# A change to a kernel

A Trainium2 kernel in raw Bass. Each change is traced through the code before it is run; then its result is given, and at the end why.

## The inputs

From the reference program:

~~~python
kernel_name = 'mk_adaln_d1_jaxref_r4_f38356'
_drawn_inputs = setup_inputs
def setup_inputs(seed: int=0):
    np.random.seed(seed)
    _w = jnp.asarray
    def _L0_attn_setup():
        import jax, jax.numpy as jnp
        import numpy as np
        HEADS = 16
        DIM_HEAD = 64
        SCALE = DIM_HEAD ** (-0.5)
        key = jax.random.key(seed)
        k1, k2, k3 = jax.random.split(key, 3)
        B, N, D = (4, 1024, 256)
        inner = HEADS * DIM_HEAD
        x = jax.random.normal(k1, (B, N, D), dtype=jnp.float32)
        w_qkv = jax.random.normal(k2, (D, 3 * inner), dtype=jnp.float32) * D ** (-0.5)
        w_out = jax.random.normal(k3, (inner, D), dtype=jnp.float32) * inner ** (-0.5)
        b_out = jnp.zeros((D,), dtype=jnp.float32)
        return {'x': x, 'w_qkv': w_qkv, 'w_out': w_out, 'b_out': b_out}
    _L0_attn_in = _L0_attn_setup()
    def _L0_ffn_setup():
        import jax, jax.numpy as jnp
        import numpy as np
        B, S, F, E, K = (4, 256, 256, 8, 2)
        H = 4 * F
        key = jax.random.key(seed)
        ks = jax.random.split(key, 7)
        def xavier(k, shape):
            fan_in, fan_out = (shape[-2], shape[-1])
            scale = jnp.sqrt(6.0 / (fan_in + fan_out))
            return jax.random.uniform(k, shape, jnp.float32, -scale, scale)
        return {'x': jax.random.normal(ks[0], (B, S, F), jnp.float32), 'Wg': xavier(ks[1], (F, E)), 'bg': jnp.zeros((E,), jnp.float32), 'W1': xavier(ks[2], (E, F, H)), 'b1': jnp.zeros((E, H), jnp.float32), 'W2': xavier(ks[3], (E, H, F)), 'b2': jnp.zeros((E, F), jnp.float32)}
    _L0_ffn_in = _L0_ffn_setup()
    _L0_c = _w((lambda *s: np.random.randn(*s).astype(np.float32) * 0.05)(1, 256))
    _L0_wmod = _w((lambda *s: np.random.randn(*s).astype(np.float32) * 0.05)(256, 6 * 256) * 256 ** (-0.5))
    _d = {'L0_attn_x': _L0_attn_in['x'], 'L0_attn_w_qkv': _L0_attn_in['w_qkv'], 'L0_attn_w_out': _L0_attn_in['w_out'], 'L0_attn_b_out': _L0_attn_in['b_out'], 'L0_ffn_Wg': _L0_ffn_in['Wg'], 'L0_ffn_bg': _L0_ffn_in['bg'], 'L0_ffn_W1': _L0_ffn_in['W1'], 'L0_ffn_b1': _L0_ffn_in['b1'], 'L0_ffn_W2': _L0_ffn_in['W2'], 'L0_ffn_b2': _L0_ffn_in['b2'], 'L0_c': _L0_c, 'L0_wmod': _L0_wmod}
    _x0 = _d['L0_attn_x']
    _d['L0_attn_x'] = jax.random.normal(jax.random.fold_in(jax.random.key(seed), 1), (1, 4096, 256), dtype=_x0.dtype)
    del _x0
    return _d
def setup_inputs(seed=0):
    import zlib
    import numpy as np
    out = dict(_drawn_inputs(seed))
    spreads = {'L0_attn_b_out': (0.0, 0.32),
     'L0_ffn_bg': (0.0, 0.504),
     'L0_ffn_b1': (0.0, 0.512),
     'L0_ffn_b2': (0.0, 0.417)}
    factors = {}
    for name, (base, spread) in spreads.items():
        noise = np.random.default_rng([zlib.crc32(name.encode()), seed]).standard_normal(out[name].shape)
        drawn = base * np.exp(spread * noise) if base else spread * noise
        out[name] = jnp.asarray(drawn.astype(out[name].dtype))
    for name, factor in factors.items():
        out[name] = (out[name] * factor).astype(out[name].dtype)
    return out
~~~

## The kernel

This version passes the check below. Parts that the changes do not touch are left out, as marked.

~~~python
from contextlib import ExitStack
import concourse.bass as bass
from concourse import mybir
F32 = mybir.dt.float32
F32R = mybir.dt.float32r
BF16 = mybir.dt.bfloat16
I32 = mybir.dt.int32
ALU = mybir.AluOpType
ACT = mybir.ActivationFunctionType
AX = mybir.AxisListType.X
P = 128
N = 4096
D = 256
C = D // P
HD = 1024
J = HD // P
DH = 64
TILES = N // P
ST = 4
SBN = TILES // ST
STOK = ST * P
E = 8
FH = 1024
M = FH // P
GT = 16
GROUPS = TILES // GT
PAIRS = TILES // 2
CH = 4
# ... lines 29 to 40 stand in the diff
def bc(ap, axis, shape):
    return ap.unsqueeze(axis).to_broadcast(shape)
class Link:
    def __init__(self, eng, sem):
        self.eng, self.sem, self.base, self.n = eng, sem, 0, 0
    def link(self, ins):
        self.n += 1
        ins.then_inc(self.sem, 1)
        self.eng.wait_ge(self.sem, self.base + self.n)
    def link_apart(self, ins, turn):
        self.link(ins)
        self.eng.sem_inc(turn, 1)
# ... lines 53 to 58 left out
        self.base = self.eng.snap(self.reg, min_val=0, max_val=60000)
# ... lines 60 to 62 left out
def adaln_block(nc, x, w_qkv, w_out, b_out, Wg, bg, W1, b1, W2, b2, cvec, wmod, out):
    ctx = ExitStack()
    with ctx:
        def sb(name, shape, dt, stack=ctx, side=None):
            return stack.enter_context(nc.sbuf_tensor(name, shape, dt, side=side))
        def sem(name):
            return ctx.enter_context(nc.semaphore(name))
        ps = ctx.enter_context(nc.psum_tensor("ps", [P, 8, 512], F32))
        ident = sb("ident", [P, P], F32)
        before_bf = sb("before_bf", [P, P], BF16)
        ones_bf = sb("ones_bf", [P, P], BF16)
# ... lines 74 to 85 stand in the diff
        silu_b = sb("silu_b", [P, C, P], F32)
        modc = sb("modc", [P, 4, C], F32)
# ... lines 88 to 96 left out
        counts_f = sb("counts_f", [P, E], F32)
        counts = sb("counts", [P, E], I32)
        blocks = sb("blocks", [P, E], I32)
# ... lines 100 to 107 left out
        a_stack = ExitStack()
        ctx_acc = sb("ctx_acc", [P, J, P], F32, a_stack)
        wvT = sb("wvT", [P, J, D], F32, a_stack)
        gate_raw, gate_s, gate_m = (wvT[:, 2 * i:2 * i + 2, :] for i in range(3))
        wout_sb = sb("wout_sb", [P, J, D], F32, a_stack)
# ... lines 113 to 118 stand in the diff
        ln_i = sb("ln_i", [P, TILES], I32, a_stack)
        ln_t = sb("ln_t", [P, TILES], F32, a_stack)
        ln_r = sb("ln_r", [P, TILES], F32, a_stack)
# ... lines 122 to 129 stand in the diff
        k_blk = sb("k_blk", [P, J], F32, a_stack)
        k_new = sb("k_new", [P, 2, J], F32, a_stack)
# ... lines 132 to 136 left out
        q_n = sb("q_n", [P, 2, ST, HD], F32, a_stack)
# ... lines 138 to 144 left out
        w1_raw = sb("w1_raw", [P, C, FH], F32, b_stack)
        w2_raw = sb("w2_raw", [P, M, D], F32, b_stack)
# ... lines 147 to 156 stand in the diff
        bn_v = sb("bn_v", [P, TILES], F32, bb_stack)
        bn_i = sb("bn_i", [P, TILES], I32, bb_stack)
# ... lines 159 to 175 left out
        spot_hi = sb("spot_hi", [P, GROUPS, 2, GT], F32, bb_stack)
        spot_lo = sb("spot_lo", [P, GROUPS, 2, GT], F32, bb_stack)
# ... lines 178 to 183 stand in the diff
        c_stack = ExitStack()
        w1_hi.append(sb("w1_hi1", [P, C, FH], F32R, c_stack))
# ... lines 186 to 200 left out
        s_wq = sem("s_wq")
        s_wk = sem("s_wk")
# ... lines 203 to 208 stand in the diff
        s_silu = sem("s_silu")
# ... lines 210 to 218 left out
        s_x = [sem(f"s_xin{i}") for i in range(SBN)]
        s_kev = sem("s_kev")
# ... lines 221 to 223 left out
        s_xt = sem("s_xt")
        s_hhi = sem("s_hhi")
        s_hlo = sem("s_hlo")
# ... lines 227 to 229 left out
        s_al = sem("s_al")
        s_kT = sem("s_kT")
        s_ctx = sem("s_ctx")
        s_acc = sem("s_acc")
        s_q = sem("s_q")
        s_qs = sem("s_qs")
        s_qe = sem("s_qe")
# ... lines 237 to 242 stand in the diff
        s_foldr = sem("s_foldr")
        s_at = sem("s_at")
        s_x1 = sem("s_x1")
        s_xo = [sem(f"s_xo{i}") for i in range(CHUNKS)]
# ... lines 247 to 257 left out
        s_rk = sem("s_rk")
# ... lines 259 to 265 stand in the diff
        s_idxr = sem("s_idxr")
# ... lines 267 to 269 left out
        s_counts = sem("s_counts")
        s_pad = sem("s_pad")
        s_b2 = sem("s_b2")
        s_wraw = sem("s_wraw")
# ... lines 274 to 295 left out
        TWO = 2
# ... lines 297 to 307 stand in the diff
        MA, MB, MG = 4, 5, 6
# ... lines 309 to 311 left out
        def xt_bank(s, c):
            return (TR, CX)[c] if s == 1 else c
# ... lines 314 to 319 stand in the diff
        def experts(eng, reg, body):
            def one(e, par, last):
                nb = eng.value_load(blocks[0:1, bass.ds(e, 1)], min_val=MINB, max_val=MAXB)
# ... lines 323 to 332 left out
        def now(eng, reg):
            return eng.snap(reg, min_val=0, max_val=N // BT * 2 + MINB * E)
# ... lines 335 to 398 left out
        def _(pool):
# ... lines 400 to 402 left out
            pool.affine_select(out=ident[:, :], in_=ident[:, :], compare_op=ALU.not_equal, fill=1.0,
                               base=0, pattern=[[-1, P]], channel_multiplier=1).then_inc(s_const, 1)
            pool.affine_select(out=before_bf[:, :], in_=before_bf[:, :], compare_op=ALU.is_gt, fill=0.0,
                               base=0, pattern=[[1, P]], channel_multiplier=-1).then_inc(s_const, 1)
            pool.memset(ones_bf[:, :], 1.0).then_inc(s_const, 1)
            pool.memset(mean_w[:, :], 1.0 / D).then_inc(s_const, 1)
            pool.iota(lane[:, :], pattern=[[-1, E]], base=E, channel_multiplier=0,
                      allow_small_or_imprecise_dtypes=True).then_inc(s_const, 1)
            pool.iota(list_start[:, :], pattern=[[N, E]], base=0, channel_multiplier=0,
# ... lines 412 to 427 stand in the diff
            def q_norm(s, i):
                pool.wait_ge(s_qr, s * ST + (i + 1))
                after(pool, s_ctx, (s - 1) * J)
                pool.tensor_tensor(q_n[:, s % 2, i, :].rearrange("p (h d) -> p h d", d=DH),
                                   q_exp[:, i % 2, :].rearrange("p (h d) -> p h d", d=DH),
                                   bc(q_rec[:, i % 2, :], 2, [P, 2 * J, DH]), ALU.mult).then_inc(s_qn, 1)
# ... lines 434 to 439 left out
            for s in range(-1, SBN - 1):
# ... lines 441 to 449 left out
                if s >= 1:
# ... lines 451 to 460 stand in the diff
            for i in range(BI):
                pool.dma_start(out[N + i * P:N + (i + 1) * P, :], pad[:, i, 0:D]).then_inc(s_added, 16)
            g = block_counter(pool, "g_pool")
            def gather(col, n):
                pool.wait_ge(s_meta, n + ONE)
                pool.wait_ge(s_bt, n + ONE)
                pool.sem_inc(s_turn_pool, 1)
                pool.tensor_copy(gid[:, :], ids[:, bass.ds(col, BI)]).then_inc(s_gid, 1)
                pool.wait_ge(s_gid, n + 1)
                pool.sem_inc(s_turn_pool, 1)
                for i in range(BI):
                    pool.indirect_dma_start(listed[:, i, :], None, xrows[:, :],
                                            bass.IndirectOffsetOnAxis(ap=gid[:, i:i + 1], axis=0)).then_inc(s_rows, 16)
            def scatter(col, gv):
                pool.wait_ge(s_added, gv * 32 + DMA2)
                pool.sem_inc(s_turn_pool, 1)
                pool.tensor_copy(y_id[:, :], ids[:, bass.ds(col, BI)]).then_inc(s_yid, 1)
                pool.wait_ge(s_yid, gv + 1)
                for i in range(BI):
                    pool.wait_ge(s_y, gv * 2 + (i + 1 + TWO))
                    pool.sem_inc(s_turn_pool, 1)
                    pool.indirect_dma_start(out[:, :], bass.IndirectOffsetOnAxis(ap=y_id[:, i:i + 1], axis=0),
                                            y[:, i, :], None, compute_op=ALU.add).then_inc(s_added, 16)
# ... lines 484 to 497 stand in the diff
            pool.wait_ge(s_added, now(pool, g) * 32 + DMA2)
            pool.sem_inc(s_done, 1)
        @block.scalar
        def _(act):
            act.sem_inc(s_gelu, FOUR)
            def h_hi(s, c):
                act.wait_ge(s_xt, s * C + (c + 1))
                if c == 0 and s >= HB:
                    act.wait_ge(s_kt, (s - HB + 1) * J)
                    act.wait_ge(s_hlo, (s - HB + 1) * C)
                bank = xt_bank(s, c)
                act.activation(h_q[:, s % HB, 0, c, :], ps[:, bank, :], ACT.Identity, bias=modc[:, 0, c:c + 1],
                               scale=modc[:, 1, c:c + 1])
                act.activation(h_all[:, c, s * STOK:(s + 1) * STOK], ps[:, bank, :], ACT.Identity, bias=modc[:, 0, c:c + 1],
                               scale=modc[:, 1, c:c + 1]).then_inc(s_hhi, 1)
# ... lines 513 to 521 left out
            def q_e(s, i):
                act.wait_ge(s_qs, s * ST + (i + 1))
# ... lines 524 to 531 stand in the diff
                after(act, s_kT, n - 1)
                act.activation(k_exp[:, n % 2, :], ps[:, KT + n % 2, :], ACT.Exp, bias=k_new[:, s % 2, j:j + 1]).then_inc(s_ke, 1)
                after(act, s_acc, n - 2 * J + 1)
                act.activation(k_alpha[:, s % 2, j:j + 1], k_new[:, 1 - s % 2, j:j + 1], ACT.Exp, scale=-1.0,
                               bias=k_new[:, s % 2, j:j + 1]).then_inc(s_al, 1)
            act.wait_ge(s_cTc, 1)
            act.activation(silu_t[:, :], silu_c[:, :], ACT.Exp, scale=-1.0).then_inc(s_silu_e, 1)
            norm_x(0)
            act.wait_ge(s_wq, 16)
            for c in range(C):
                act.activation(wqk_hi[:, c, 0:HD], wqk_raw[:, c, 0:HD], ACT.Copy).then_inc(s_whqk, 1)
# ... lines 543 to 546 left out
            for c in range(C):
                act.activation(wqk_hi[:, c, HD:2 * HD], wqk_raw[:, c, HD:2 * HD], ACT.Copy).then_inc(s_whqk, 1)
# ... lines 549 to 551 left out
            for c in range(C):
                h_hi(1, c)
            q_e(0, 2)
# ... lines 555 to 570 stand in the diff
                    act.activation(wvT[:, 4 * half:4 * half + 4, :].rearrange("p j f -> p (j f)"),
                                   ps[:, 2 * half:2 * half + 2, :].rearrange("p b f -> p (b f)"), ACT.Copy).then_inc(s_wvTc, 1)
            k_ev(KN - 1)
            for b in range(4):
                act.wait_ge(s_cw, b + 1)
                act.activation(cw[:, 2 * b:2 * b + 2, :].rearrange("p j d -> p (j d)"), ps[:, b, :], ACT.Copy).then_inc(s_cwc, 1)
            def w_part(par, n):
                if n < 2:
                    act.activation(w1_hi[par][:, n, :], w1_raw[:, n, :], ACT.Copy).then_inc(s_whi, 1)
                else:
                    m = slice((n - 2) * 4, (n - 2) * 4 + 4)
                    act.activation(w2_hi[par][:, m, :], w2_raw[:, m, :], ACT.Copy).then_inc(s_whi, 1)
# ... lines 583 to 586 left out
            def normal(c):
                act.wait_ge(s_ln2, c // GCH + 1)
                act.wait_ge(s_xo[c], 16)
                for t in range(c * CH, (c + 1) * CH):
                    act.activation(x_all[:, t, :], x_all[:, t, :], ACT.Identity, bias=bn_b[:, t:t + 1], scale=bn_r[:, t:t + 1]).then_inc(s_rown, 1)
            def soft(g):
                act.wait_ge(s_lgs, g + 1)
                act.activation(probs[:, :, :], logit[:, :, :], ACT.Exp).then_inc(s_pe, 1)
            def lo_hot(c):
                g, cc = divmod(c, GCH)
                act.wait_ge(s_lohi, g + 1)
                after(act, s_idx, c - GCH + 1)
                n = sum(b not in LO_ON_DVE for b in range(c))
                for k in range(2):
                    for i in range(CH):
                        act.activation(at_lo[:, cc, k, i, :], iota_lo[:, :], ACT.Abs, bias=spot_lo[:, g, k, cc * CH + i:cc * CH + i + 1]).then_inc(s_abs, 1)
                act.wait_ge(s_abs, (n + 1) * 2 * CH)
# ... lines 604 to 626 stand in the diff
                act.wait_ge(s_bt, n + 1 + ONE)
                if not isinstance(n, int):
                    act.wait_ge(s_blo, n)
                    act.sem_inc(s_turn_act, 1)
                for c in range(C):
                    act.activation(xT_full[:, c, :], ps[:, XTB, c * BT:(c + 1) * BT], ACT.Identity,
                                   bias=modc[:, 2, c:c + 1], scale=modc[:, 3, c:c + 1]).then_inc(s_bfull, 1)
            block_full(0)
            def expert(e, par, nb, last):
                def rows_block(prepare):
                    gv = now(act, g)
# ... lines 638 to 665 left out
        def _(dve):
# ... lines 667 to 691 left out
            def q_a(s, i):
                n = s * ST + i
                dve.wait_ge(s_q, n + 1)
                after(dve, s_qn, n - 1)
                b = (i % 2) * 2
                q = ps[:, b:b + 2, :].rearrange("p b (h d) -> p (b h) d", d=DH)
                link(dve.tensor_reduce(q_max[:, i % 2, :], q, AX, ALU.max))
                dve.tensor_tensor(q_exp[:, i % 2, :].rearrange("p (h d) -> p h d", d=DH), q,
                                  bc(q_max[:, i % 2, :], 2, [P, 2 * J, DH]), ALU.subtract).then_inc(s_qs, 1)
            def q_b(s, i):
                dve.wait_ge(s_qe, s * ST + (i + 1))
                link(dve.tensor_reduce(q_sum[:, i % 2, :], q_exp[:, i % 2, :].rearrange("p (h d) -> p h d", d=DH), AX, ALU.add))
                dve.reciprocal(q_rec[:, i % 2, :], q_sum[:, i % 2, :]).then_inc(s_qr, 1)
# ... lines 705 to 753 left out
            def acc(n):
                s, j = divmod(n, J)
                dve.wait_ge(s_ctx, n + 1)
                dve.wait_ge(s_al, n + 1)
                after(dve, s_acc, n - J + 1)
# ... lines 759 to 774 stand in the diff
                    dve.tensor_scalar(gate_s[:, :, :], gate_raw[:, :, :], 0.0, 2.0, ALU.is_ge, ALU.mult)
                    link(dve.tensor_scalar(gate_m[:, :, :], gate_raw[:, :, :], -1.0, None, ALU.mult))
                    link(dve.tensor_tensor(gate_m[:, :, :], gate_m[:, :, :], gate_raw[:, :, :], ALU.max))
# ... lines 778 to 801 stand in the diff
                    last = dve.bn_stats(bn_s[:, t, :], x_all[:, t, :])
                return last
            def residual(q):
                dve.wait_ge(s_at, q + 1)
                dve.tensor_tensor(x_all[:, 2 * q:2 * q + 2, :], ps[:, AT + q % 3, :].rearrange("p (i d) -> p i d", d=D),
                                  x_all[:, 2 * q:2 * q + 2, :], ALU.add).then_inc(s_x1, 2)
# ... lines 808 to 825 stand in the diff
                                       bc(bn_r[:, r], 2, shape), ALU.mult))
                link(dve.tensor_tensor(logit[:, :, :], logit[:, :, :], bc(bg_bc[:, :], 1, shape), ALU.add))
# ... lines 828 to 844 stand in the diff
                link(dve.tensor_reduce(red[:, :], cand[:, :, :], AX, ALU.add))
# ... lines 846 to 851 stand in the diff
                link(dve.tensor_tensor(list_next[:, :], list_next[:, :], ps[:, LG + g, RK0 + GT * E:RK0 + (GT + 1) * E], ALU.add))
                link(dve.tensor_tensor(spot_e[:, :, :, :], bc(spot[:, :, :], 1, [P, 2, GT, E]), pick[:, :, :, :], ALU.mult))
                link(dve.tensor_reduce(spot_k[:, :, :], spot_e[:, :, :, :], AX, ALU.add))
                link(dve.tensor_copy(spot_i[:, :, :], spot_k[:, :, :]))
# ... lines 856 to 861 stand in the diff
                for k in range(2):
# ... lines 863 to 894 stand in the diff
            dve.wait_ge(s_b2, 16)
# ... lines 896 to 905 left out
            def expert(e, par, nb, last_expert):
                def rows_block(prepare):
                    chain.begin()
                    gv = now(dve, g)
# ... lines 910 to 941 left out
        def _(pe):
# ... lines 943 to 955 left out
            def x_T(s):
                pe.wait_ge(s_xn, s + 1)
                if s >= 2:
                    pe.wait_ge(s_qs, (s - 1) * ST + 1)
                for c in range(C):
# ... lines 961 to 981 stand in the diff
            pe.wait_ge(s_cTc, 1)
# ... lines 983 to 1014 left out
            def k_T(n):
                pe.wait_ge(s_ke, n + 1)
                if n == 0:
                    pe.wait_ge(s_hhi, 2 * C)
# ... lines 1019 to 1022 left out
            def c_mm(n):
                s, j = divmod(n, J)
                if j == 0:
                    pe.wait_ge(s_qn, (s + 1) * ST)
# ... lines 1027 to 1045 stand in the diff
                        pe.wait_ge(s_qs, TILES)
                        pe.wait_ge(s_fold_in, 32)
# ... lines 1048 to 1093 left out
            def ranks(g):
                pe.wait_ge(s_ch, g + 1)
                pe.matmul(ps[:, LG + g, RK0:RK0 + (GT + 1) * E], before_bf[:, :], chosen_bf[:, g, :, :], start=True, stop=False)
                for i in range(GT):
                    last = pe.matmul(ps[:, LG + g, RK0 + (i + 1) * E:RK0 + (GT + 1) * E], ones_bf[:, :],
                                     bc(chosen_bf[:, g, i, :], 1, [P, GT - i, E]), start=False, stop=i == GT - 1)
# ... lines 1100 to 1111 stand in the diff
                                         start=c == 0 and k == 0 and i == 0, stop=c == CHUNKS - 1 and k == 1 and i == CH - 1)
                last.then_inc(s_idx, 1)
            for q in range(AHEAD):
                attend(q)
            for q in range(PAIRS):
                rows_T(q)
# ... lines 1118 to 1127 stand in the diff
                pe.wait_ge(s_rows, n * 32 + 32)
                for c in range(C):
# ... lines 1130 to 1133 left out
            def expert(e, par, nb, last_expert):
                pe.wait_ge(s_wlo, e + 1)
                pe.sem_inc(s_turn_pe, 1)
                with pe.Fori(0, nb) as b:
                    gv = now(pe, g)
# ... lines 1139 to 1148 left out
                    def second(i, chunks):
# ... lines 1150 to 1183 left out
~~~

## The check

Each version is built for the chip and then run in the instruction-level simulator with its race detector on. The run must end, and the outputs must be finite and agree with the reference within bounds. A version can fail by a data race, a semaphore race, a deadlock, NaN or inf, wrong values, a read of memory that it has not written, or a refusal by the build. The simulator fills memory that was never written with NaN and refuses most reads of bytes that still belong to an earlier tile. The race detector takes semaphore waits and drains, with what follows from them, as order. Queue order serves between TensorE's matmuls and transposes, except in the row-tile case below; on another engine it does not order a compute instruction's write after an earlier compute instruction's read, whatever the distance. It also counts as data races, when nothing orders them, two engines on one PSUM bank and 32-partition quadrant, reads included; two matmuls from different row tiles of one tiling mode into one bank and quadrant; and two Pool instructions in which different Q7 cores both read or both write the same 16 partitions, the cores being counted from each operand's start partition. A wait on an engine's compute instruction covers its earlier compute instructions. Most reads of SBUF or PSUM bytes last written under another tensor's name are refused, padding included.

## Change 1, to the kernel above

~~~diff
--- before.py
+++ after.py
@@ -29,12 +29,13 @@
 CHUNKS = TILES // CH
 GCH = GT // CH
 HB = 3
+KR = 3
 BT = 256
 BI = BT // P
 COLS = N // P
 ROW = D + E
 MAXB = N // BT
-MINB = 2
+MINB = 3
 EPS = 1e-5
 SCALE = DH ** -0.5
 BIG = 3.0e38
@@ -74,12 +75,7 @@
         lane = sb("lane", [P, E], F32)
         list_start = sb("list_start", [P, E], F32)
         list_next = sb("list_next", [P, E], F32)
-        token_of = sb("token_of", [P, TILES], F32)
         mean_w = sb("mean_w", [P, P], F32)
-        iota_lo = sb("iota_lo", [P, P], F32)
-        iota_neg = sb("iota_neg", [P, P], F32)
-        iota_hi = sb("iota_hi", [P, E * COLS], F32)
-        pad_row = sb("pad_row", [P, E * COLS], F32)
         ids = sb("ids", [P, E * COLS], I32)
         silu_c = sb("silu_c", [P, C], F32)
         silu_t = sb("silu_t", [P, C], F32)
@@ -113,6 +109,7 @@
         wqk_hi = sb("wqk_hi", [P, C, 2 * HD], F32R, a_stack)
         wqk_lo = sb("wqk_lo", [P, C, 2 * HD], F32R, a_stack)
         xn = sb("xn", [P, ST, D], F32, a_stack)
+        ctx_n = xn.rearrange("p t (a e) -> p (t a) e", e=P)
         ln_s = sb("ln_s", [P, TILES, 6], F32, a_stack)
         ln_a = sb("ln_a", [P, TILES, 2], F32, a_stack)
         ln_v = sb("ln_v", [P, TILES], F32, a_stack)
@@ -122,8 +119,9 @@
         ln_b = sb("ln_b", [P, TILES], F32, a_stack)
         h_q = sb("h_q", [P, HB, 2, C, STOK], F32R, a_stack)
         k_exp = sb("k_exp", [P, 2, STOK], F32, a_stack)
-        k_tok = sb("k_tok", [P, 2, ST, P], F32, a_stack)
+        k_tok = sb("k_tok", [P, KR, ST, P], F32, a_stack)
         q_exp = sb("q_exp", [P, 2, HD], F32, a_stack)
+        cw = q_exp.rearrange("p a (j d) -> p (a j) d", d=D)
         q_max = sb("q_max", [P, 2, 2 * J], F32, a_stack)
         q_sum = sb("q_sum", [P, 2, 2 * J], F32, a_stack)
         q_rec = sb("q_rec", [P, 2, 2 * J], F32, a_stack)
@@ -147,10 +145,6 @@
         listed = sb("listed", [P, BI, ROW], F32, b_stack)
         pad = sb("pad", [P, BI, ROW], F32, b_stack)
         bb_stack = ExitStack()
-        fold_stack = ExitStack()
-        ctx_n = sb("ctx_n", [P, J, P], F32, fold_stack)
-        cw = sb("cw", [P, J, D], F32, fold_stack)
-        fold_stack.close()
         fold = sb("fold", [P, C, D], F32, bb_stack)
         bn_s = sb("bn_s", [P, TILES, 6], F32, bb_stack)
         bn_a = sb("bn_a", [P, TILES, 2], F32, bb_stack)
@@ -178,6 +172,11 @@
         weights = sb("weights", [P, TILES, E], F32, bb_stack)
         at_hi = sb("at_hi", [P, GCH, 2, CH, E * COLS], F32R, bb_stack)
         at_lo = sb("at_lo", [P, GCH, 2, CH, P], F32R, bb_stack)
+        token_of = sb("token_of", [P, TILES], F32, bb_stack)
+        iota_lo = sb("iota_lo", [P, P], F32, bb_stack)
+        iota_neg = sb("iota_neg", [P, P], F32, bb_stack)
+        iota_hi = sb("iota_hi", [P, E * COLS], F32, bb_stack)
+        pad_row = sb("pad_row", [P, E * COLS], F32, bb_stack)
         pad_t = sb("pad_t", [P, E * COLS], F32, bb_stack)
         bb_stack.close()
         ab_stack.close()
@@ -203,6 +202,7 @@
         s_small = sem("s_small")
         s_fold_in = sem("s_fold_in")
         s_const = sem("s_const")
+        s_iota = sem("s_iota")
         s_cT = sem("s_cT")
         s_cTc = sem("s_cTc")
         s_silu_e = sem("s_silu_e")
@@ -237,6 +237,7 @@
         s_qr = sem("s_qr")
         s_qn = sem("s_qn")
         s_ctxn = sem("s_ctxn")
+        s_zero = sem("s_zero")
         s_cw = sem("s_cw")
         s_cwc = sem("s_cwc")
         s_fold = sem("s_fold")
@@ -259,7 +260,8 @@
         s_spot = sem("s_spot")
         s_lohi = sem("s_lohi")
         s_abs = sem("s_abs")
-        s_hiA = sem("s_hiA")
+        s_hiD = sem("s_hiD")
+        s_hiP = sem("s_hiP")
         s_loA = sem("s_loA")
         s_loD = sem("s_loD")
         s_idx = sem("s_idx")
@@ -297,11 +299,14 @@
         FOUR = 4
         ONE = 1
         DMA2 = 32
-        CONSTS = 12
-        LO_ON_DVE = (5, 7)
+        CONSTS = 7
+        IOTAS = 5
+        LO_ON_DVE = (1, 3, 5, 7)
+        HI_ON_DVE = (4, 6)
         KT, TR, CX = 4, 6, 7
         LN_OF = (0, 1, 2, 2, 3, 3, 3, 3)
         KN = SBN * J
+        LAST = KN - J
         AT, IX, RT, LG = 0, 3, 4, 6
         AHEAD = 3
         RK0 = GT * E
@@ -314,6 +319,10 @@
         def three(pairs):
             ops = [(a, b) for (ah, al), (bh, bl) in pairs for a, b in ((ah, bh), (ah, bl), (al, bh))]
             return [(a, b, i == 0, i == len(ops) - 1) for i, (a, b) in enumerate(ops)]
+        def products(n):
+            lo = n - 1 - (3 if n - 1 < LAST else 2)
+            hi = n - (3 if n < LAST else 2)
+            return range(max(lo + 1, 0), hi + 1)
         def after(eng, sem_, count):
             if count > 0:
                 eng.wait_ge(sem_, count)
@@ -412,16 +421,6 @@
                       allow_small_or_imprecise_dtypes=True).then_inc(s_const, 1)
             pool.iota(list_next[:, :], pattern=[[N, E]], base=0, channel_multiplier=0,
                       allow_small_or_imprecise_dtypes=True).then_inc(s_const, 1)
-            pool.iota(token_of[:, :], pattern=[[P, TILES]], base=-N, channel_multiplier=1,
-                      allow_small_or_imprecise_dtypes=True).then_inc(s_const, 1)
-            pool.iota(iota_lo[:, :], pattern=[[1, P]], base=0, channel_multiplier=0,
-                      allow_small_or_imprecise_dtypes=True).then_inc(s_const, 1)
-            pool.iota(iota_neg[:, :], pattern=[[-1, P]], base=0, channel_multiplier=0,
-                      allow_small_or_imprecise_dtypes=True).then_inc(s_const, 1)
-            pool.iota(iota_hi[:, :], pattern=[[1, E * COLS]], base=0, channel_multiplier=0,
-                      allow_small_or_imprecise_dtypes=True).then_inc(s_const, 1)
-            pool.iota(pad_row[:, :].rearrange("p (a b) -> p a b", b=BI), pattern=[[0, E * COLS // BI], [P, BI]], base=0,
-                      channel_multiplier=1, allow_small_or_imprecise_dtypes=True).then_inc(s_const, 1)
             def h_lo(s, c):
                 pool.wait_ge(s_hhi, s * C + (c + 1))
                 pool.tensor_tensor(h_q[:, s % HB, 1, c, :], h_all[:, c, s * STOK:(s + 1) * STOK], h_q[:, s % HB, 0, c, :].bitcast(F32), ALU.subtract).then_inc(s_hlo, 1)
@@ -451,10 +450,36 @@
                     add_bias(s - 1)
             add_bias(SBN - 2)
             add_bias(SBN - 1)
+            pool.wait_ge(s_ctx, KN)
+            pool.wait_ge(s_acc, KN)
+            pool.wait_ge(s_al, KN)
+            pool.iota(token_of[:, :], pattern=[[P, TILES]], base=-N, channel_multiplier=1,
+                      allow_small_or_imprecise_dtypes=True).then_inc(s_iota, 1)
+            pool.iota(iota_lo[:, :], pattern=[[1, P]], base=0, channel_multiplier=0,
+                      allow_small_or_imprecise_dtypes=True).then_inc(s_iota, 1)
+            pool.iota(iota_neg[:, :], pattern=[[-1, P]], base=0, channel_multiplier=0,
+                      allow_small_or_imprecise_dtypes=True).then_inc(s_iota, 1)
+            pool.iota(iota_hi[:, :], pattern=[[1, E * COLS]], base=0, channel_multiplier=0,
+                      allow_small_or_imprecise_dtypes=True).then_inc(s_iota, 1)
+            pool.iota(pad_row[:, :].rearrange("p (a b) -> p a b", b=BI), pattern=[[0, E * COLS // BI], [P, BI]], base=0,
+                      channel_multiplier=1, allow_small_or_imprecise_dtypes=True).then_inc(s_iota, 1)
             pool.wait_ge(s_whi, 2)
             pool.tensor_tensor(w1_lo[0][:, :, :], w1_raw[:, :, :], w1_hi[0][:, :, :].bitcast(F32), ALU.subtract)
             pool.wait_ge(s_whi, 4)
             pool.tensor_tensor(w2_lo[0][:, :, :], w2_raw[:, :, :], w2_hi[0][:, :, :].bitcast(F32), ALU.subtract).then_inc(s_wlo, 1)
+            def hi_hot(c):
+                g, cc = divmod(c, GCH)
+                pool.wait_ge(s_lohi, g + 1)
+                after(pool, s_idx, c - GCH + 1)
+                for k in range(2):
+                    for i in range(CH):
+                        last = pool.tensor_scalar(at_hi[:, cc, k, i, :], iota_hi[:, :], spot_hi[:, g, k, cc * CH + i:cc * CH + i + 1],
+                                                  token_of[:, c * CH + i:c * CH + i + 1], ALU.is_equal, ALU.mult)
+                last.then_inc(s_hiP, 1)
+            pool.wait_ge(s_iota, IOTAS)
+            for c in range(CHUNKS):
+                if c not in HI_ON_DVE:
+                    hi_hot(c)
             for c in range(CHUNKS):
                 pool.wait_ge(s_xo[c], 16)
             pool.wait_ge(s_counts, 1)
@@ -484,14 +509,20 @@
             pool.wait_ge(s_xr, 16 * (BI + CHUNKS + GROUPS))
             pool.wait_ge(s_idxr, 1)
             gather(0, 0)
+            gather(BI, 1)
             def expert(e, par, nb, last):
-                with pool.Fori(1, nb) as b:
+                with pool.Fori(0, nb - 2) as b:
                     gv = now(pool, g)
-                    gather(e * COLS + b * BI, gv + 1)
-                    scatter(e * COLS + b * BI - BI, gv)
+                    gather(e * COLS + b * BI + 2 * BI, gv + 2)
+                    scatter(e * COLS + b * BI, gv)
                     pool.reg_add(g, g, 1)
                 gv = now(pool, g)
-                gather(0 if last else (e + 1) * COLS, gv + 1)
+                gather(0 if last else (e + 1) * COLS, gv + 2)
+                scatter(e * COLS + nb * BI - 2 * BI, gv)
+                pool.reg_add(g, g, 1)
+                gv = now(pool, g)
+                if not last:
+                    gather((e + 1) * COLS + BI, gv + 2)
                 scatter(e * COLS + nb * BI - BI, gv)
                 pool.reg_add(g, g, 1)
             experts(pool, g, expert)
@@ -524,8 +555,8 @@
                 act.activation(q_exp[:, i % 2, :], q_exp[:, i % 2, :], ACT.Exp, scale=SCALE).then_inc(s_qe, 1)
             def k_ev(n):
                 act.wait_ge(s_kT, n + 1)
-                after(act, s_ctx, n - 1)
-                act.activation(k_tok[:, n % 2, :, :].rearrange("p t e -> p (t e)"), ps[:, TR, :], ACT.Copy).then_inc(s_kev, 1)
+                after(act, s_ctx, n - KR + 1)
+                act.activation(k_tok[:, n % KR, :, :].rearrange("p t e -> p (t e)"), ps[:, TR, :], ACT.Copy).then_inc(s_kev, 1)
             def k_e(n):
                 s, j = divmod(n, J)
                 act.wait_ge(s_nm, n + 1)
@@ -555,16 +586,20 @@
             q_e(0, 3)
             for n in range(KN):
                 s, j = divmod(n, J)
+                k_e(n)
                 if n:
                     k_ev(n - 1)
-                k_e(n)
                 if s + 2 < SBN:
                     if j < 2:
                         norm_x(s + 2, range(2 * j, 2 * j + 2))
-                    elif j < 2 + C:
-                        h_hi(s + 2, j - 2)
-                if s + 1 < SBN and j % 2:
-                    q_e(s + 1, j // 2)
+                    elif j == 3:
+                        for c in range(C):
+                            h_hi(s + 2, c)
+                if j % 2 == 0:
+                    if j and s + 1 < SBN:
+                        q_e(s + 1, j // 2 - 1)
+                    elif not j and s:
+                        q_e(s, ST - 1)
                 if s == SBN - 1 and j in (6, 7):
                     half = j - 6
                     act.wait_ge(s_wvT, half + 1)
@@ -604,23 +639,27 @@
                 one = at_lo[:, cc, :, :, :].rearrange("p k i c -> p (k i c)")
                 act.activation(one, one.bitcast(F32), ACT.Relu, scale=-1.0, bias=1.0).then_inc(s_loA, 1)
             act.wait_ge(s_const, CONSTS)
+            act.wait_ge(s_iota, IOTAS)
             for q in range(PAIRS):
                 copy_T(q)
-                if q == 2:
-                    act.wait_ge(s_wraw, 32)
-                    for n in range(4):
-                        w_part(0, n)
-                if q >= PAIRS // 2 + 1 and q % 2:
-                    normal((q - PAIRS // 2 - 1) // 2)
-            soft(0)
-            for c in range(GCH, CHUNKS):
-                normal(c)
-            lo_hot(0)
-            lo_hot(1)
+                if 2 <= q < 6:
+                    if q == 2:
+                        act.wait_ge(s_wraw, 32)
+                    w_part(0, q - 2)
+                if q == 9:
+                    soft(0)
+                if 10 <= q < 14:
+                    normal(q - 10)
+                if q == 14:
+                    lo_hot(0)
+            lo_hot(2)
+            normal(4)
+            normal(5)
             soft(1)
-            for c in range(2, CHUNKS):
-                if c not in LO_ON_DVE:
-                    lo_hot(c)
+            normal(6)
+            normal(7)
+            lo_hot(4)
+            lo_hot(6)
             act.wait_ge(s_counts, 1)
             g = block_counter(act, "g_act")
             def block_full(n):
@@ -759,16 +798,18 @@
                 dve.scalar_tensor_tensor(ctx_acc[:, j, :], ctx_acc[:, j, :], k_alpha[:, s % 2, j:j + 1], ps[:, CX, 0:P], ALU.mult, ALU.add).then_inc(s_acc, 1)
             for n in range(KN):
                 s, j = divmod(n, J)
+                for m in products(n - 1):
+                    acc(m)
                 k_m(n)
-                if s + 1 < SBN:
+                s_, i = (s + 1, j // 2 - 1) if j >= 2 else (s, ST - 1)
+                if 0 < s_ < SBN:
                     if j % 2:
-                        q_a(s + 1, j // 2)
-                    elif j:
-                        q_b(s + 1, j // 2 - 1)
-                if 0 < s and j == 0:
-                    q_b(s, ST - 1)
-                if n >= 2:
-                    acc(n - 2)
+                        q_b(s_, i)
+                    else:
+                        q_a(s_, i)
+                if s == SBN - 1 and j == 1:
+                    dve.wait_ge(s_xt, SBN * C)
+                    dve.memset(ctx_n[:, :, :], 0.0).then_inc(s_zero, 1)
                 if s == 0 and j == 7:
                     layer_norm((4, 5, 6, 7))
                 if s == 1 and j == 7:
@@ -778,24 +819,24 @@
                     link(dve.tensor_scalar(gate_m[:, :, :], gate_m[:, :, :], 0.25, None, ALU.max))
                     link(dve.scalar_tensor_tensor(gates[:, :, :], gate_s[:, :, :], 1.0, gate_m[:, :, :], ALU.subtract, ALU.mult))
                     dve.tensor_tensor(bo_bc[:, :], bo_bc[:, :], gates[:, 0, :], ALU.mult).then_inc(s_gate, 1)
-            acc(KN - 2)
-            acc(KN - 1)
+            for m in (KN - 3, KN - 2, KN - 1):
+                acc(m)
             dve.wait_ge(s_acc, KN)
             dve.wait_ge(s_kev, KN)
             dve.wait_ge(s_qn, TILES)
-            dve.memset(ctx_n[:, :, :], 0.0)
             for h in range(2):
                 r = slice(h * DH, (h + 1) * DH)
                 last = dve.tensor_reduce(k_sum[r, :], ctx_acc[r, :, r], AX, ALU.add)
             link(last)
             link(dve.reciprocal(k_rec[:, :], k_sum[:, :]))
+            dve.wait_ge(s_zero, 1)
             for h in range(2):
                 r = slice(h * DH, (h + 1) * DH)
                 last = dve.tensor_tensor(ctx_n[r, :, r], ctx_acc[r, :, r], bc(k_rec[r, :], 2, [DH, J, DH]), ALU.mult)
             last.then_inc(s_ctxn, 1)
-            dve.memset(pad[:, :, :], 0.0).then_inc(s_pad, 1)
             dve.wait_ge(s_fold, 1)
             dve.tensor_tensor(fold[:, :, :], ps[:, 4:6, 0:D], bc(gates[:, 0, :], 1, [P, C, D]), ALU.mult).then_inc(s_foldr, 1)
+            dve.memset(pad[:, :, :], 0.0).then_inc(s_pad, 1)
             dve.memset(chosen_bf[:, :, GT:GT + 1, :], 0.0)
             def stats(q):
                 for t in (2 * q, 2 * q + 1):
@@ -808,18 +849,19 @@
                 if q % (GT // 2):
                     dve.wait_ge(s_x1, 2 * q)
                     stats(q - 1)
-            def deviation(g):
-                r = slice(g * GT, (g + 1) * GT)
+            def spread(g):
                 dve.wait_ge(s_x1, (g + 1) * GT)
                 link(stats((g + 1) * GT // 2 - 1))
-                for t in range(r.start, r.stop):
+                for t in range(g * GT, (g + 1) * GT):
                     last = dve.bn_aggr(bn_a[:, t, :], bn_s[:, t, :])
                 link(last)
+            def root(g):
+                r = slice(g * GT, (g + 1) * GT)
                 link(dve.tensor_scalar(bn_v[:, r], bn_a[:, r, 1], EPS, None, ALU.add))
                 inverse_root(bn_r[:, r], bn_v[:, r], bn_i[:, r], bn_t[:, r])
                 dve.scalar_tensor_tensor(bn_b[:, r], bn_a[:, r, 0], -1.0, bn_r[:, r], ALU.mult, ALU.mult).then_inc(s_ln2, 1)
             shape = [P, GT, E]
-            def route(g):
+            def scale(g):
                 r = slice(g * GT, (g + 1) * GT)
                 dve.wait_ge(s_lg, (g + 1) * GT // 2)
                 link(dve.tensor_tensor(logit[:, :, :], ps[:, LG + g, 0:GT * E].rearrange("p (t e) -> p t e", e=E),
@@ -828,17 +870,21 @@
                 link(dve.tensor_reduce(red[:, :], logit[:, :, :], AX, ALU.max))
                 dve.tensor_tensor(logit[:, :, :], logit[:, :, :], bc(red[:, :], 2, shape), ALU.subtract).then_inc(s_lgs, 1)
                 dve.wait_ge(s_lgs, g + 1)
+            def first(g):
                 link(dve.scalar_tensor_tensor(cand[:, :, :], logit[:, :, :], 0.0, bc(lane[:, :], 1, shape), ALU.is_equal, ALU.mult))
                 link(dve.tensor_reduce(red[:, :], cand[:, :, :], AX, ALU.max))
                 link(dve.tensor_tensor(pick[:, 0, :, :], cand[:, :, :], bc(red[:, :], 2, shape), ALU.is_equal))
                 link(dve.scalar_tensor_tensor(rest[:, :, :], pick[:, 0, :, :], -BIG, logit[:, :, :], ALU.mult, ALU.add))
                 link(dve.tensor_reduce(red[:, :], rest[:, :, :], AX, ALU.max))
+            def second(g):
                 link(dve.tensor_tensor(cand[:, :, :], rest[:, :, :], bc(red[:, :], 2, shape), ALU.is_equal))
                 link(dve.tensor_tensor(cand[:, :, :], cand[:, :, :], bc(lane[:, :], 1, shape), ALU.mult))
                 link(dve.tensor_reduce(red[:, :], cand[:, :, :], AX, ALU.max))
                 link(dve.tensor_tensor(pick[:, 1, :, :], cand[:, :, :], bc(red[:, :], 2, shape), ALU.is_equal))
                 dve.tensor_tensor(chosen_bf[:, g, 0:GT, :], pick[:, 0, :, :], pick[:, 1, :, :], ALU.add).then_inc(s_ch, 1)
                 dve.wait_ge(s_ch, g + 1)
+            def weigh(g):
+                r = slice(g * GT, (g + 1) * GT)
                 dve.wait_ge(s_pe, g + 1)
                 link(dve.tensor_reduce(total[:, :], probs[:, :, :], AX, ALU.add))
                 link(dve.tensor_tensor(cand[:, :, :], probs[:, :, :], chosen_bf[:, g, 0:GT, :], ALU.mult))
@@ -846,6 +892,7 @@
                 link(dve.scalar_tensor_tensor(red[:, :], total[:, :], 1e-8, red[:, :], ALU.mult, ALU.add))
                 link(dve.reciprocal(red[:, :], red[:, :]))
                 dve.tensor_tensor(weights[:, r, :], cand[:, :, :], bc(red[:, :], 2, shape), ALU.mult).then_inc(s_wts, 1)
+            def place(g):
                 dve.wait_ge(s_rk, g + 1)
                 link(dve.tensor_tensor(spot[:, :, :], ps[:, LG + g, RK0:RK0 + GT * E].rearrange("p (t e) -> p t e", e=E),
                                        bc(list_next[:, :], 1, shape), ALU.add))
@@ -856,6 +903,13 @@
                 link(dve.tensor_scalar(spot_c[:, :, :], spot_i[:, :, :], P.bit_length() - 1, None, ALU.arith_shift_right))
                 link(dve.tensor_copy(spot_hi[:, g, :, :], spot_c[:, :, :]))
                 dve.scalar_tensor_tensor(spot_lo[:, g, :, :], spot_hi[:, g, :, :], float(P), spot_k[:, :, :], ALU.mult, ALU.subtract).then_inc(s_lohi, 1)
+                dve.wait_ge(s_lohi, g + 1)
+            def count_blocks():
+                link(dve.tensor_tensor(counts_f[:, :], list_next[:, :], list_start[:, :], ALU.subtract))
+                link(dve.tensor_scalar(counts_f[:, :], counts_f[:, :], float(BT - 1), None, ALU.add))
+                link(dve.tensor_copy(counts[:, :], counts_f[:, :]))
+                link(dve.tensor_scalar(blocks[:, :], counts[:, :], BT.bit_length() - 1, None, ALU.arith_shift_right))
+                dve.tensor_scalar(blocks[:, :], blocks[:, :], MINB, None, ALU.max).then_inc(s_counts, 1)
             def hi_hot(c):
                 g, cc = divmod(c, GCH)
                 after(dve, s_idx, c - GCH + 1)
@@ -863,32 +917,47 @@
                     for i in range(CH):
                         last = dve.tensor_scalar(at_hi[:, cc, k, i, :], iota_hi[:, :], spot_hi[:, g, k, cc * CH + i:cc * CH + i + 1],
                                                  token_of[:, c * CH + i:c * CH + i + 1], ALU.is_equal, ALU.mult)
-                last.then_inc(s_hiA, 1)
+                last.then_inc(s_hiD, 1)
             def lo_hot(c):
                 g, cc = divmod(c, GCH)
+                after(dve, s_idx, c - GCH + 1)
                 where = [P, 2, CH, P]
                 dve.tensor_tensor(at_lo[:, cc, :, :, :], iota_neg[:, :].unsqueeze(1).unsqueeze(1).to_broadcast(where),
                                   bc(spot_lo[:, g, :, cc * CH:(cc + 1) * CH], 3, where), ALU.is_equal).then_inc(s_loD, 1)
             dve.wait_ge(s_bo, SBN)
             dve.wait_ge(s_const, CONSTS)
-            for g in range(GROUPS):
-                for q in range(g * GT // 2, (g + 1) * GT // 2):
-                    residual(q)
-                deviation(g)
-            for g in range(GROUPS):
-                route(g)
-                if g == GROUPS - 1:
-                    link(dve.tensor_tensor(counts_f[:, :], list_next[:, :], list_start[:, :], ALU.subtract))
-                    link(dve.tensor_scalar(counts_f[:, :], counts_f[:, :], float(BT - 1), None, ALU.add))
-                    link(dve.tensor_copy(counts[:, :], counts_f[:, :]))
-                    link(dve.tensor_scalar(blocks[:, :], counts[:, :], BT.bit_length() - 1, None, ALU.arith_shift_right))
-                    link(dve.tensor_scalar(blocks[:, :], blocks[:, :], MINB, None, ALU.max))
-                    dve.sem_inc(s_counts, 1)
-                dve.wait_ge(s_lohi, g + 1)
-                for c in range(g * GCH, (g + 1) * GCH):
-                    hi_hot(c)
-                    if c in LO_ON_DVE:
-                        lo_hot(c)
+            dve.wait_ge(s_iota, IOTAS)
+            for q in range(PAIRS):
+                residual(q)
+                if q == 8:
+                    spread(0)
+                if q == 9:
+                    root(0)
+                if q == 10:
+                    scale(0)
+                    first(0)
+                if q == 11:
+                    second(0)
+                if q == 12:
+                    weigh(0)
+                if q == 13:
+                    place(0)
+                if q == 14:
+                    lo_hot(1)
+                if q == 15:
+                    lo_hot(3)
+            spread(1)
+            root(1)
+            scale(1)
+            first(1)
+            second(1)
+            weigh(1)
+            place(1)
+            hi_hot(4)
+            lo_hot(5)
+            count_blocks()
+            hi_hot(6)
+            lo_hot(7)
             dve.wait_ge(s_idx, CHUNKS)
             link(dve.scalar_tensor_tensor(pad_t[:, :], ps[:, IX, 0:E * COLS], 0.0, pad_row[:, :], ALU.is_ge, ALU.mult))
             dve.scalar_tensor_tensor(ids[:, :], ps[:, IX, 0:E * COLS], float(N), pad_t[:, :], ALU.add, ALU.add).then_inc(s_idxr, 1)
@@ -961,21 +1030,23 @@
                     for t in range(ST):
                         last = pe.transpose(ps[:, xt_bank(s, c), t * P:(t + 1) * P], xn[:, t, c * P:(c + 1) * P], ident[:, :])
                     last.then_inc(s_xt, 1)
-            def q_mm(s, i):
+            def q_mm(s, i, halves=(0, 1)):
                 n = s * ST + i
-                if i == 0:
-                    pe.wait_ge(s_hlo, s * C + C)
-                if i == 2 and 1 <= s < SBN - 1:
-                    pe.wait_ge(s_hhi, (s + 2) * C)
-                after(pe, s_qs, n - 1)
+                if 0 in halves:
+                    if i == 0:
+                        pe.wait_ge(s_hlo, s * C + C)
+                    if i == 2 and 1 <= s < SBN - 1:
+                        pe.wait_ge(s_hhi, (s + 2) * C)
+                    after(pe, s_qs, n - 1)
                 b = (i % 2) * 2
                 tok = slice(i * P, (i + 1) * P)
                 h = h_q[:, s % HB, :, :, :]
-                for half in range(2):
+                for half in halves:
                     col = slice(half * 512, (half + 1) * 512)
                     for a, w, st, sp_ in three([((h[:, 0, c, tok], h[:, 1, c, tok]), (wqk_hi[:, c, col], wqk_lo[:, c, col])) for c in range(C)]):
                         last = pe.matmul(ps[:, b + half, :], a, w, start=st, stop=sp_)
-                last.then_inc(s_q, 1)
+                if 1 in halves:
+                    last.then_inc(s_q, 1)
             pe.wait_ge(s_silu, 1)
             pe.wait_ge(s_wmod[0], 16)
             modulation(MA, (0, 1)).then_inc(s_mod, 1)
@@ -1027,19 +1098,19 @@
                 pe.wait_ge(s_kev, n + 1)
                 after(pe, s_acc, n)
                 for t in range(ST):
-                    last = pe.matmul(ps[:, CX, 0:P], k_tok[:, n % 2, t, :], q_n[:, s % 2, t, j * P:(j + 1) * P], start=t == 0, stop=t == ST - 1)
+                    last = pe.matmul(ps[:, CX, 0:P], k_tok[:, n % KR, t, :], q_n[:, s % 2, t, j * P:(j + 1) * P], start=t == 0, stop=t == ST - 1)
                 last.then_inc(s_ctx, 1)
             for n in range(KN):
                 s, j = divmod(n, J)
                 k_mm(n)
                 if n >= 1:
                     k_T(n - 1)
-                if n >= 2:
-                    c_mm(n - 2)
-                if s + 2 < SBN and j == 2:
+                for m in products(n):
+                    c_mm(m)
+                if s + 2 < SBN and j == 3:
                     x_T(s + 2)
-                if s + 1 < SBN and j % 2 == 0:
-                    q_mm(s + 1, j // 2)
+                if s + 1 < SBN:
+                    q_mm(s + 1, j // 2, (j % 2,))
                 if s == SBN - 1 and j in (5, 6):
                     half = j - 5
                     if half == 0:
@@ -1100,12 +1171,14 @@
                 last.then_inc(s_rk, 1)
             def index(c):
                 cc = c % GCH
-                pe.wait_ge(s_hiA, c + 1)
-                on_dve = [b for b in LO_ON_DVE if b <= c]
+                if c in HI_ON_DVE:
+                    pe.wait_ge(s_hiD, sum(b <= c for b in HI_ON_DVE))
+                else:
+                    pe.wait_ge(s_hiP, c + 1 - sum(b <= c for b in HI_ON_DVE))
                 if c in LO_ON_DVE:
-                    pe.wait_ge(s_loD, len(on_dve))
+                    pe.wait_ge(s_loD, sum(b <= c for b in LO_ON_DVE))
                 else:
-                    pe.wait_ge(s_loA, c + 1 - len(on_dve))
+                    pe.wait_ge(s_loA, c + 1 - sum(b <= c for b in LO_ON_DVE))
                 for k in range(2):
                     for i in range(CH):
                         last = pe.matmul(ps[:, IX, 0:E * COLS], at_lo[:, cc, k, i, :], at_hi[:, cc, k, i, :],
@@ -1118,10 +1191,14 @@
                 if q + AHEAD < PAIRS:
                     attend(q + AHEAD)
                 logits(q)
-            for g in range(GROUPS):
-                ranks(g)
-                for c in range(g * GCH, (g + 1) * GCH):
-                    index(c)
+                if q == 12:
+                    ranks(0)
+            index(0)
+            index(1)
+            index(2)
+            ranks(1)
+            for c in range(3, CHUNKS):
+                index(c)
             pe.wait_ge(s_counts, 1)
             g = block_counter(pe, "g_pe")
             def block_T(n):
~~~

### Trace

1. Hunks in order.
 - Constants: KR=3, MINB 2→3.
 - `token_of`, `iota_lo`, `iota_neg`, `iota_hi` and `pad_row` move from `ctx` to `bb_stack`. `ctx_n` becomes a view of `xn`, `cw` a view of `q_exp`; `fold_stack` goes.
 - `k_tok` has three slots. New semaphores: s_iota, s_zero, s_hiD, s_hiP. CONSTS=7, IOTAS=5. `products(n)` sets the context lag.
 - Pool: iotas issued later, `hi_hot` for six chunks, gathers two blocks ahead.
 - ACT: `k_e` before `k_ev`; `h_hi`, `q_e`, `normal`, `soft` and `lo_hot` reordered.
 - DVE: `acc` first in each trip, `q_a`/`q_b` shifted, early zero of `ctx_n`, later `pad` memset, routing cut into pieces, `count_blocks`.
 - PE: `q_mm` in halves, `x_T` at j=3, new `index` waits, `ranks(0)` inside the row loop.

2. Views. `xn` has 4·256=1024 floats, `ctx_n` 8·128=1024. `q_exp` has 2048, `cw` 8·256=2048. Can the zeroing meet a reader of `xn`? `dve.wait_ge(s_xt, SBN * C)` asks for 16, the count after x_T(7), which PE issues at s=5, j=3. The later product waits `s_zero` 1. For `cw`, ACT waits s_cw; its PE producer takes `ctx_n`, whose DVE producer came after `s_qn` TILES, `s_ctxn` following. Pool's last `q_exp` read is therefore finished. Both views keep the owner's name.

3. Is every product issued once? products(2) has hi=-1 and is empty; products(3)=[0]; products(55)=[52]; products(56)=[53,54]; products(63)=[61]. The unchanged tail, in left-out lines, must issue 62 and 63, which lag 2 leaves just as before. DVE uses products(n-1): n=57 gives acc 53 and 54, n=63 gives 60, and its tail is 61, 62, 63. The counts agree.

4. Do these cycle? At PE n=56, c_mm(54) needs s_acc 54, hence acc(53), first on DVE at n=57. Of PE's work, acc(53) needs only c_mm(53), already issued. No cycle. Slots: k_ev(n-1) asks s_ctx n-3, which is c_mm(n-4), the last user of slot (n-1)%3. k_e(n) asks s_kT n-1, so k_T(n-2) has left `k_exp[n%2]`.

5. Q path. Halves run at j=2i and 2i+1; q_a(s+1,i) at j=2i+2; q_b at 2i+3, with i=3 at j=0 and 1 of the next superblock. c_mm(8s) waits s_qn (s+1)·4 at n=8s+3, or n=58 for s=7; q_b(s,3) comes at 8s+1, ahead of either. x_T(s+2) at j=3 writes banks 0 and 1 after q_a(s+1,0), by the s_qs wait. The half running around it, i=1, has banks 2 and 3. q_mm(s+1,2) at j=4 waits s_hhi (s+3)·2, both `h_hi` issued by ACT at j=3. One doubt remains: were Pool's `h_lo(s+2)` queued behind q_norm(s+1,3), q_mm(s+2,0) at j=0 would wait on q_b at j=1, which needs a later k_mm. The Pool loop's order lies in left-out lines.

6. Moved iotas. Writers of CONSTS: two affine_selects, two memsets, three iotas =7; of IOTAS five. Consumers wait s_iota on Pool, ACT and DVE. Their bytes now may lie over attention buffers. Pool waits s_ctx, s_acc and s_al at KN, so `k_tok`, `q_n`, `k_alpha`, `h_q`, `wqk_hi` and `wqk_lo` are past their last use. `ctx_acc`, `xn` and `q_exp` live on into the fold; offsets cannot be formed from printed lines, but the iotas follow about 48 KiB of `at_hi`/`at_lo` plus the rest of `bb_stack`. `pad` moved behind `s_fold`, after the fold's readers.

7. One-hot counts. index(5) asks s_hiP 6-1=5, and Pool's order is 0,1,2,3,5. index(7) asks 6; index(6) asks s_hiD 2. Low side: index(2) asks s_loA 2 (chunks 0,2), index(4) asks 3, index(7) asks s_loD 4. Slot reuse: hi_hot(4) asks s_idx 1, lo_hot(5) asks 2, hi_hot(6) 3, lo_hot(7) 4, each the previous holder. Pool's operands are SBUF only, full 128 partitions, so no Q7 core crosses another.

8. Could the interleaved routing lock? ACT soft(0) after copy_T(9) waits scale(0), on DVE after residual(10). That needs attend(10), issued at PE q=7; scale needs logits(7). Neither needs ACT beyond copy_T(9). place(0) at q=13 needs ranks(0) after logits(12), and ACT has lo_hot(0) only after copy_T(14). place(1) needs ranks(1) behind index(0..2), whose factors need only s_lohi 1. ACT reaches soft(1) after root(1) and scale(1), which precede DVE's wait in weigh(1). `normal(3)` at ACT q=13 overwrites tiles 12–15, read by rows_T up to pair 7 and already copied. Bank 6 carries group 0 and bank 7 group 1; the Trainium skill guards PSUM by bank × quadrant, and s_lg, s_ch and s_rk separate PE from DVE in each.

9. `count_blocks` ends with a counted instruction instead of a link. DVE's own later load of `blocks` follows `link(pad_t...)`, whose wait covers the earlier DVE write; other engines wait s_counts 1.

10. Gathers. Expert with nb=3: the loop has one trip: gather block 2, scatter 0; then next expert's block 0, scatter 1; then its block 1, scatter 2. The last expert omits that final gather, so gathers total 2+T-1=T+1, as before (1+T). gather(n) waits s_meta and s_bt n+1, the consumption of block n-1, hence `gid` and `listed` are free. The Trainium skill says a DMA's data have landed only at the full increment; block_T(n) asks n·32+32. gather(gv+2) waits on consuming gv+1, needing only scatter(gv-1) for the preceding `y`, if DVE's meta copy precedes its y writes, which left-out lines decide. Highest column: 224+13·2+4+2=256, inside `ids`. now's bound is 32+24=56.

11. Forecast: every printed count balances and no certain fault appears. The riskiest new access is the iota writes over attention bytes, closed for their readers by `pool.wait_ge(s_ctx, KN)` and its two neighbours. The unseen Pool order and offsets keep some doubt. A pass is expected.

Verdict before the run: it passes the check (chance of passing: 75 in 100).

### Result

The version passed the check. It also gave the right result on a Trainium2 chip.

## Why change 1 passed

A near version failed with a data race:

~~~text
RaceCondition: Single-core race (core 0)
WRITE(cw) without proper synchronization with prior op READ(xn) which is PE instruction #1389, but this WRITE is only synchronized with PE instructions through #1388.
Prior Instruction I-6690 :  PE Matmult out=[dt.float32@ps_set+512:[[4096, 128], [1, 256]]] in=[dt.float32@wout_sb_set+512:[[2048, 128], [1, 256]], dt.float32@xn_set+256:[[1024, 128], [1, 128]]] start_tensor_calc=True stop_tensor_calc=True tile_size=(128, 128) tile_position=(0, 0) 
[cut]
~~~

From that version to this one:

~~~diff
--- before.py
+++ after.py
@@ -122,4 +122,5 @@
         k_tok = sb("k_tok", [P, KR, ST, P], F32, a_stack)
         q_exp = sb("q_exp", [P, 2, HD], F32, a_stack)
+        cw = q_exp.rearrange("p a (j d) -> p (a j) d", d=D)
         q_max = sb("q_max", [P, 2, 2 * J], F32, a_stack)
         q_sum = sb("q_sum", [P, 2, 2 * J], F32, a_stack)
@@ -145,7 +146,4 @@
         pad = sb("pad", [P, BI, ROW], F32, b_stack)
         bb_stack = ExitStack()
-        fold_stack = ExitStack()
-        cw = sb("cw", [P, J, D], F32, fold_stack)
-        fold_stack.close()
         fold = sb("fold", [P, C, D], F32, bb_stack)
         bn_s = sb("bn_s", [P, TILES, 6], F32, bb_stack)
@@ -923,4 +921,5 @@
             def lo_hot(c):
                 g, cc = divmod(c, GCH)
+                after(dve, s_idx, c - GCH + 1)
                 where = [P, 2, CH, P]
                 dve.tensor_tensor(at_lo[:, cc, :, :, :], iota_neg[:, :].unsqueeze(1).unsqueeze(1).to_broadcast(where),
~~~

The change puts `ctx_n` in the bytes of `xn`. PE still reads those bytes while ACT evacuates the folded weights: ACT waits only `act.wait_ge(s_cw, b + 1)` per bank, so its first copy may run while PE reads `ctx_n` for later banks. `cw` must therefore not share bytes with `xn`. The line `cw = q_exp.rearrange("p a (j d) -> p (a j) d", d=D)` ensures that: `q_exp` is a separate live tensor of 2048 floats, exactly what `cw` needs. Its last Pool reads are behind `dve.wait_ge(s_qn, TILES)`, which precedes `s_ctxn`.

In the near version `cw` was its own tensor from `fold_stack`, and the message shows a `cw` write meeting a `READ(xn)` by a PE Matmult. The offsets fit: `xn_set+256` is block 2 of 128, `wout_sb_set+512` is block 2 of 256, and `ps_set+512` is bank 1. The write is ordered only through #1388, so it is likely the copy of bank 0 after `s_cw` 1; the message does not print the writer's engine. The deciding rule comes from the message: the write needs a wait covering the read. The added `after(dve, s_idx, c - GCH + 1)` in `lo_hot` concerns `at_lo` reuse, and no message shows that fault.

The trace in hindsight. The forecast was right, and step 2 comes nearest to the deciding place: it recounts `cw` as 2048 floats in `q_exp` and orders it after Pool's reads through `s_qn` TILES. It does not say that PE keeps reading `ctx_n` while ACT writes `cw`, so the separation from `xn` is only implied; step 11 names the iota writes as riskiest instead. Step 7 does test the added `s_idx` wait: `lo_hot(5)` asks 2 and `lo_hot(7)` asks 4, both right. Steps 3, 5, 6 and 10 rested partly on left-out lines: the PE tail, Pool's `h_lo` order, the offsets under the moved iotas, and DVE's meta copy. The result settles these for this version.

To carry over. When a change makes a scratch tensor a view of an older buffer, check that the tensor written from its products, bank by bank, does not share bytes with it: a wait on one bank's matmuls leaves the later banks' reads open.
